# A change to a kernel

A Trainium2 kernel in raw Bass. Each change is traced through the code before it is run; then its result is given, and at the end why.

## The inputs

From the reference program:

~~~python
kernel_name = 'mk_gnn_ffn_d2_gnn_r16_f707b8'
~~~

The reference program's inputs, by name, type and shape:

~~~text
x: float32 [3125, 256]
src: int32 [100000]
dst: int32 [100000]
edge_attr_64: float32 [100000, 64]
L0_gnn_W1: float32 [320, 512]
L0_gnn_b1: float32 [512]
L0_gnn_W2: float32 [512, 256]
L0_gnn_b2: float32 [256]
L0_ffn_gate_w: float32 [256, 16]
L0_ffn_gate_b: float32 [16]
L0_ffn_w1: float32 [16, 256, 512]
L0_ffn_w2: float32 [16, 256, 512]
L0_ffn_w3: float32 [16, 512, 256]
L1_gnn_W: float32 [256, 256]
L1_gnn_b: float32 [256]
L1_ffn_attention_mask: float32 [8, 1, 1, 256]
L1_ffn_wr: float32 [256, 1]
L1_ffn_br: float32 [1]
L1_ffn_w1: float32 [256, 1024]
L1_ffn_b1: float32 [1024]
L1_ffn_w2: float32 [1024, 256]
L1_ffn_b2: float32 [256]
~~~

## The kernel

This version passes the check below. Parts that the changes do not touch are left out, as marked.

~~~python
from contextlib import ExitStack
import concourse.bass as bass
from concourse import mybir
ALU = mybir.AluOpType
ACT = mybir.ActivationFunctionType
AX = mybir.AxisListType
F32 = mybir.dt.float32
BF16 = mybir.dt.bfloat16
F16 = mybir.dt.float16
I32 = mybir.dt.int32
U32 = mybir.dt.uint32
N = 3125
NT = 25
D = 256
NE = 100000
E0 = 782
EL = NE - 127 * E0
EC = 784
CH = 782
SL = 1848
SLP = 1920
NSB = SLP // 128
NB8 = SL // 8
KT = 44
KR = 126
GE = 1024
NG = 98
NQ = NG + NT - 1
LASTROW = (NE - GE) // 8
PADS = NG * GE - NE
RA = 8
G_ALL = 24
DB = 6
NX = 16
HID = 512
NS = 64
SC = 1024
PADNODE = 4095
YS = 1024.0
KEEP = 1561
NR = 13
LNEPS = 1e-5
NW = 3
LANE0 = (0, 22, 43)
RG = 4
NAB = 8
AB0 = 2
NEV = 4
OHR = 8
ABANK = (5, 7, 1)
SUM_AT, SQ_AT, XT_AT, PART_AT = 4, 20, 41, 47
NCS = EC // 8
OHS = ((0, 9), (9, 18), (18, NT))
G0 = 4
HB = 28600
SHIFTS = (27, 23, 19, 15, 11, 7, 3, 0)
GROUPS = [list(range(a, min(a + 4, NT))) for a in range(0, NT, 4)]
COMB = [list(range(a, min(a + 2, NT))) for a in range(0, NT, 2)]
NSY = 3
NYV = 8
GROUPS3 = [list(range(a, min(a + 4, NR))) for a in range(0, NR, 4)]
NGR = len(GROUPS)
PASSES = [list(range(0, 10)), list(range(10, 19)), list(range(19, 25))]
PAIRS = [[p[i:i + 2] for i in range(0, len(p), 2)] for p in PASSES]
ALL_PAIRS = [pr for p in PAIRS for pr in p]
NP_ = len(ALL_PAIRS)
TBANK = [7] * 10 + [7, 0, 1]
OBANK = [3] * 5 + [6] * 5 + [6, 2, 7]
RS1 = 1
RS2 = RS1 + NGR
RS3 = RS2 + len(COMB)
(V_CST, V_DF, V_NM0, V_IDX, V_YIDX, V_SHIFT0, V_COLS, V_M, V_SLOT, V_SLOT1, V_SLOT2, V_EI, V_IDS, V_DEG, V_DINV, V_TWO, V_RID,
 V_GID, V_SID) = range(1, 20)
P_STA, P_CNT, P_ROW, P_POS, P_CW, P_IDS, P_TWO, P_RID = range(1, 9)
A_CNT, A_EXP, A_CW, A_DEG = range(1, 5)
class Cut:
    def __init__(self, arena, at=0):
        self.arena, self.at = arena, at
    def __call__(self, shape, dt=F32):
        n = 1
        for s in shape:
            n *= s
        words = n if dt not in (BF16, F16) else (n + 1) // 2
        assert self.at + words <= HB, (self.at, words)
        v = self.arena[:, self.at:self.at + words]
        self.at += words
        if dt in (BF16, F16):
            v = v.bitcast(dt)[:, 0:n]
        elif dt != F32:
            v = v.bitcast(dt)
        if len(shape) == 2:
            v = v.rearrange("p (a b) -> p a b", b=shape[1])
        elif len(shape) == 3:
            v = v.rearrange("p (a b c) -> p a b c", b=shape[1], c=shape[2])
        return v
class Lane:
    def __init__(self, e):
        self.e, self.got, self.n, self.at = e, {}, {}, None
    def wait_ge(self, sem, val):
        if val > self.got.get(sem.name, 0):
            self.e.wait_ge(sem, val)
            self.got[sem.name] = val
    def done(self, ins, sem):
        ins.then_inc(sem, 1)
        self.n[sem.name] = self.n.get(sem.name, 0) + 1
        self.at = (sem, self.n[sem.name])
        return self.at
    def hold(self):
        if self.at:
            self.wait_ge(*self.at)
def bc(ap, axis, n):
    v = ap.unsqueeze(axis)
    shape = list(v.shape)
    shape[axis] = n
    return v.broadcast_to(shape)
def row(v):
    return v.rearrange("(a n) -> a n", a=1)
def lane_slot(i):
    return LANE0[i % NW] + i // NW
def accumulator(n, i):
    if n == 0:
        return i // 2, i % 2
    if n == 1:
        return (5 + i // 2, i % 2) if i < 4 else ((i - 4) // 2, i % 2)
    return 3 + i // 2, i % 2
def y_rows(k):
    return min(KR * (k + 1), NT * 128)
def part_slot(h):
    return PART_AT + 4 * h // 3
def before_slot(i, q):
    return G0 + ((NB8 - G0) * (4 * i + q)) // (4 * NS)
def program(nc, x, src, dst, attr, gW1, gb1, gW2, gb2, gate_w, gate_b, ew1, ew2, ew3,
            cW, cb, amask, wr, br, fw1, fb1, fw2, fb2, out):
    ctx = ExitStack()
    with ctx:
        def sb(name, shape, dt=F32):
            return ctx.enter_context(nc.sbuf_tensor(name, shape, dt))
        def sem(name):
            return ctx.enter_context(nc.semaphore(name))
        def sems(name, n):
            return [sem(f"{name}{i}") for i in range(n)]
        PS = [ctx.enter_context(nc.psum_tensor(f"ps{i}", [128, 512], F32)) for i in range(8)]
        X = sb("X", [128, NT, D])
        XB = sb("XB", [128, NT, D])
# ... lines 145 to 163 left out
        cbr = sb("cbr", [128, D])
        wrr = sb("wrr", [128, D])
        brr = sb("brr", [128, 1])
        fb1c = sb("fb1c", [128, 8])
        fb2r = sb("fb2r", [128, D])
        CB = sb("CB", [128, SLP], BF16)
        BB = sb("BB", [128, SLP], BF16)
# ... lines 171 to 209 left out
        tab = sb("tab", [128, 8, 15], I32)
        late = sb("late", [128, NR])
        slo = sb("slo", [128, EC], BF16)
        shi = sb("shi", [128, EC], BF16)
# ... lines 214 to 218 left out
        xt_d = nc.dram_tensor("xt_scr", [NT * 128, D], F32).ap()
        y2_d = nc.dram_tensor("y2_scr", [NT * 256, D], F32).ap()
        a_d = nc.dram_tensor("a_scr", [SL * 75 * 128], F16).ap()
        xh_d = nc.dram_tensor("xh_scr", [NT * 128, D], F32).ap()
        x3_d = nc.dram_tensor("x3_scr", [NT * 128, D], F32).ap()
        y_d = nc.dram_tensor("y_scr", [NT * 128, 512], F16).ap()
        dc_d = nc.dram_tensor("dc_scr", [CH * 128], I32).ap()
        sc_d = nc.dram_tensor("sc_scr", [CH * 128], I32).ap()
        cnt_d = nc.dram_tensor("cnt_scr", [SLP], F32).ap()
# ... lines 228 to 257 left out
        TOP = HB - 3 * SLP
# ... lines 259 to 270 left out
        CT = ca([2, 512])
# ... lines 272 to 275 left out
        HT = ca([2, 4, 512])
# ... lines 277 to 279 left out
        def part_of(g, c):
            n = 128 * len(GROUPS[g])
            if c < 2:
                return part[:, 1024 * g + n * c:1024 * g + n * c + n]
            return XB[:, GROUPS[g][0]:GROUPS[g][-1] + 1, :].rearrange("p t d -> p (t d)")[:, n * (c - 2):n * (c - 1)]
        ca = Cut(arena, mlp_end)
        idb = ca([NT, 2], BF16)
        M = ca([NX, NT, 2], BF16)
# ... lines 288 to 333 left out
        cz = ca([2, D])
        jk = ca([D])
        wsum = ca([NT])
        wm = ca([NT])
        ca = Cut(arena)
        XT3 = ca([2, 2, 512])
        HT3 = ca([8, 512])
        xg = ca([NR, D])
        ohr = ca([8, 128, 4], BF16)
        x3g = ca([NR, D])
        yz = ca([2, D])
        cmp3 = ca([15, NT], BF16)
# ... lines 346 to 358 left out
        pl = ca([NT], I32)
        hi1 = ca([NT, NR], BF16)
        rid = ca([NT, 2 * NR], BF16)
        ids = ca([NR])
        gid = ca([NR], U32)
        sid = ca([NR], U32)
        wg = ca([NR])
        p3 = pos3.rearrange("p a b -> p (a b)")
        assert ca.at <= KT * 256 + NT * 256
# ... lines 368 to 375 left out
        ld_e1, ld_e2, ld_e3 = sems("ld_e1_", NW), sems("ld_e2_", NW), sems("ld_e3_", NW)
        ld_xs = sems("ld_xs", 4)
        st_ys = sems("st_ys", 4)
        ld_g = sems("ld_g", RG)
        ld_ab = sems("ld_ab", NAB)
        st_x3, st_out, st_fin = sem("st_x3"), sem("st_out"), sem("st_fin")
        ld_xg = sems("ld_xg", len(GROUPS3))
        g_iota = sem("g_iota")
        (a_part, a_seg, a_cry, a_sum, a_sq, a_rs, a_xh0, a_xt, a_ct, a_ht, a_xh1, a_xt1, a_once, a_cols, a_xT, a_silu, a_adj,
# ... lines 385 to 393 left out
        (p_once, p_drel, p_seg, p_part, p_deg, p_xt, p_tp, p_hid, p_out, p_gt, p_gm, p_xT, p_h1, p_h2, p_y,
         p_cols, p_adj, p_k, p_t3, p_conv, p_tot, p_xt3, p_h3, p_y3) = (sem("p_" + n) for n in (
            "once", "drel", "seg", "part", "deg", "xt", "tp", "hid", "out", "gt", "gm", "xT", "h1", "h2", "y",
            "cols", "adj", "k", "t3", "conv", "tot", "xt3", "h3", "y3"))
        def sync_program(eng):
# ... lines 399 to 410 left out
            for k in range(NQ):
# ... lines 412 to 449 left out
                if k == 30:
                    eng.dma_start(cbr[:, :], row(cb).broadcast_to([128, D])).then_inc(ld_w1, 16)
                    eng.dma_start(wrr[:, :], wr.rearrange("d o -> o d").broadcast_to([128, D])).then_inc(ld_w1, 16)
                if k == 32:
                    eng.dma_start(brr[:, :], br.rearrange("(a n) -> a n", a=1).broadcast_to([128, 1])).then_inc(ld_w1, 16)
                    eng.dma_start(fb1c[:, :], fb1.rearrange("(c p) -> p c", p=128), allow_slow_non_contiguous=True).then_inc(ld_w1, 16)
                    eng.dma_start(fb2r[:, :], row(fb2).broadcast_to([128, D])).then_inc(ld_w1, 16)
# ... lines 457 to 490 left out
            def adjacency_out(m):
                n = min(16, SL - 16 * m)
                e.wait_ge(a_adj, 4 * m + n // 4)
                eng.dma_start(a_d[m * 16 * 75 * 128:(m * 16 + n) * 75 * 128].rearrange("(s p b) -> p s b", p=75, b=128),
                              ev[0:75, m % NEV, 0:n, :]).then_inc(st_A[m % NEV], 16)
# ... lines 496 to 512 left out
            for i in range(NS + 1):
                while i < NS and 2 * (m + 1) <= before_slot(i, 0):
                    adjacency_out(m)
                    m += 1
                if i and i - 1 + NW < NS:
                    expert_weights(i - 1 + NW)
                if i == NS - 2:
# ... lines 520 to 537 left out
            def y_out(g):
                a, b = COMB[g][0], COMB[g][-1] + 1
                if g >= NSY:
                    e.wait_ge(st_y[g % NSY], 16 * (g // NSY))
                e.wait_ge(v_yl, b)
                eng.dma_start(y_d[a * 128:b * 128, :].rearrange("(t p) d -> p t d", p=128), yhl[:, a:b, :]).then_inc(st_y[g % NSY], 16)
# ... lines 544 to 557 left out
            e.wait_ge(st_out, 16 * (NP_ + 2))
            e.wait_ge(st_fin, 16 * NR)
        def pool_program(eng):
            e = Lane(eng)
            def iota(ap, pattern, sem_, base=0, cm=0):
                eng.iota(ap, pattern=pattern, base=base, channel_multiplier=cm,
                         allow_small_or_imprecise_dtypes=True).then_inc(sem_, 1)
# ... lines 565 to 585 left out
            iota(tab[:, 7, :], [[1, 15]], g_iota, base=1)
            iota(late[:, :], [[128, NR]], g_iota, cm=1)
            eng.memset(onesb[:, :], 1.0).then_inc(g_iota, 1)
            e.wait_ge(v_once, V_IDX)
            e.wait_ge(st_dc, 96)
            for into, frm in ((Dg, dc_d), (Sg, sc_d)):
                for k in range(NSB):
                    e.wait_ge(p_seg, 30 + 3 * (k + NSB * (into is Sg)))
                    eng.indirect_dma_start(into[:, k, :], None, frm.rearrange("(i c) -> i c", c=128),
                                           bass.IndirectOffsetOnAxis(ap=cidx[:, k:k + 1], axis=0)).then_inc(ld_DS, 16)
            def tokens(i):
                m = lane_slot(i)
                e.wait_ge(v_once, V_IDS)
                e.wait_ge(st_xt, 16 * NGR)
                e.wait_ge(p_xT, i - 3)
                eng.indirect_dma_start(xsb[:, i % 4, :], None, xt_d,
                                       bass.IndirectOffsetOnAxis(ap=tok_in[:, m:m + 1], axis=0)).then_inc(ld_xs[i % 4], 16)
            for i in range(4):
                tokens(i)
            for i in range(NS):
                if i + 4 < NS:
                    tokens(i + 4)
                m = lane_slot(i)
                e.wait_ge(v_yb, i + 1)
                eng.indirect_dma_start(
                    y2_d, bass.IndirectOffsetOnAxis(ap=tok_out[:, m:m + 1], axis=0), yb[:, i % 4, :], None,
                    bounds_check=NT * 256 - 1, oob_is_err=False).then_inc(st_ys[i % 4], 16)
            for k in range(KT):
                for g in range((y_rows(k) - 1) // 256 + 1):
                    e.wait_ge(st_y[g % NSY], 16 * (g // NSY + 1))
                e.wait_ge(p_k, k - NYV + 1)
                for i in range(NEV):
                    e.wait_ge(st_A[i], 16 * len(range(i, (SL + 15) // 16, NEV)))
                eng.indirect_dma_start(yv[0:KR, k, :], None, y_d[0:y_rows(k), :],
                                       bass.IndirectOffsetOnAxis(ap=yidx[0:KR, k:k + 1], axis=0)).then_inc(ld_yv[k % NYV], 16)
            def results(g):
                a, b = g[0], g[-1] + 1
                e.wait_ge(v_res, b)
                eng.dma_start(xh_d[a * 128:b * 128, :].rearrange("(t p) d -> p t d", p=128), XB[:, a:b, :]).then_inc(st_x3, 16)
                eng.dma_start(x3_d[a * 128:b * 128, :].rearrange("(t p) d -> p t d", p=128), X[:, a:b, :]).then_inc(st_x3, 16)
                f = min(b, NT - 1)
                if a < f:
                    eng.dma_start(out[a * 128:f * 128, :].rearrange("(t p) d -> p t d", p=128), X[:, a:f, :]).then_inc(st_out, 16)
                if b == NT:
                    for i, j in ((0, 48), (48, N - (NT - 1) * 128)):
                        eng.dma_start(out[(NT - 1) * 128 + i:(NT - 1) * 128 + j, :], X[i:j, NT - 1, :]).then_inc(st_out, 16)
            for pr in ALL_PAIRS:
                results(pr)
            def pull(r, into, frm, sem_):
                e.wait_ge(v_once, V_GID)
                e.wait_ge(st_x3, 16 * 2 * NP_)
                e.wait_ge(p_k, KT * len(PASSES))
                eng.indirect_dma_start(into[:, r, :], None, frm,
                                       bass.IndirectOffsetOnAxis(ap=gid[:, r:r + 1], axis=0)).then_inc(sem_, 16)
            for r in range(NR):
                pull(r, xg, xh_d, ld_xg[r // 4])
            for r in range(NR):
                e.wait_ge(p_h3, 2 * r + 1)
                pull(r, x3g, x3_d, ld_xg[r // 4])
            for r in range(NR):
                e.wait_ge(v_y, r + 1)
                e.wait_ge(v_once, V_SID)
                e.wait_ge(st_out, 16 * (NP_ + 2))
                eng.indirect_dma_start(
                    out, bass.IndirectOffsetOnAxis(ap=sid[:, r:r + 1], axis=0), x3g[:, r, :], None,
                    bounds_check=N - 1, oob_is_err=False).then_inc(st_fin, 16)
        def scalar_program(eng):
            e = Lane(eng)
            eng.dma_start(X[:, 0:NT - 1, :], x[0:(NT - 1) * 128, :].rearrange("(t p) d -> p t d", p=128)).then_inc(ld_x, 16)
            e.wait_ge(v_pad, 3)
            for a, b in ((0, 48), (48, N - (NT - 1) * 128)):
                eng.dma_start(X[a:b, NT - 1, :], x[(NT - 1) * 128 + a:(NT - 1) * 128 + b, :]).then_inc(ld_x, 16)
            def normalize(t, sem_):
                eng.activation(XB[:, t, :], X[:, t, :], ACT.Identity, bias=nm[:, t:t + 1],
                               scale=rs[:, t:t + 1]).then_inc(sem_, 1)
            def x_turned(t):
                e.wait_ge(p_xt, t + 1)
                eng.activation(XB[:, t, :], PS[7][:, 0:256], ACT.Identity).then_inc(a_xt, 1)
            def parts_out(*units):
                for u in units:
                    e.wait_ge(p_part, units[-1] + 1)
                    e.wait_ge(a_xt, GROUPS[u // 4][-1] + 1)
                    eng.activation(part_of(u // 4, u % 4), PS[u % 4][:, 0:128 * len(GROUPS[u // 4])], ACT.Identity).then_inc(a_part, 1)
            e.wait_ge(v_goff, 2)
            for m in range(NQ):
                if m == 13:
                    e.wait_ge(p_once, P_CNT)
                    for q in range(4):
                        ins = eng.activation(counts[0:1, 480 * q:480 * q + 480], PS[q][0:1, 0:480], ACT.Identity)
                    ins.then_inc(a_once, 1)
                if XT_AT + 1 <= m < XT_AT + 1 + NT:
                    x_turned(m - XT_AT - 1)
                for u in range(4 * NGR):
                    if m == part_slot(2 * u + 1) + 1 and u % 4 != 2:
                        parts_out(*((u,) if u % 4 < 2 else (u - 1, u)))
                window = eng.value_load(hqi[0:1, m:m + 1], min_val=0, max_val=NT - 1)
                e.wait_ge(p_seg, m + 1)
                if m + 1 < NQ:
                    eng.activation(carry[:, m % 2, :], PS[4 + m % 3][:, 0:65], ACT.Identity,
                                   scale=keep[:, m + 1:m + 2]).then_inc(a_cry, 1)
                e.wait_ge(a_seg, m)
                eng.activation(agg[:, bass.ds(window, 1), :].rearrange("p a b -> p (a b)"), PS[4 + m % 3][:, 0:65],
                               ACT.Identity).then_inc(a_seg, 1)
                for t in range(2 * (m - SUM_AT), min(2 * (m - SUM_AT) + 2, NT)):
                    if t >= 0:
                        e.wait_ge(ld_x, 48)
                        eng.activation(XB[:, t, :], X[:, t, :], ACT.Identity, scale=1.0 / D,
                                       accum_out=mv[:, t, 0:1]).then_inc(a_sum, 1)
                for t in range(2 * (m - SQ_AT), min(2 * (m - SQ_AT) + 2, NT)):
                    if t >= 0:
                        e.wait_ge(v_once, V_NM0)
                        e.wait_ge(a_sum, t + 1)
                        eng.activation(XB[:, t, :], X[:, t, :], ACT.Square, bias=nm[:, t:t + 1],
                                       accum_out=mv[:, t, 1:2]).then_inc(a_sq, 1)
                if m == SQ_AT + 13:
                    e.wait_ge(a_sq, NT)
                    eng.activation(rs[:, :], mv[:, :, 1], ACT.Sqrt, bias=epsc[:, 0:1], scale=1.0 / D).then_inc(a_rs, 1)
                if XT_AT - 1 <= m < XT_AT - 1 + NT:
                    e.wait_ge(v_once, V_SHIFT0)
                    normalize(m - XT_AT + 1, a_xh0)
            def turned(gi):
                if gi < NGR:
                    n = 128 * len(GROUPS[gi])
                    e.wait_ge(p_tp, gi + 1)
                    e.wait_ge(p_hid, 4 * (gi - 1))
                    e.wait_ge(v_agg, gi + 1)
                    eng.activation(CT[0:64, gi % 2, 0:n], PS[7][0:64, 0:n], ACT.Identity).then_inc(a_ct, 1)
            def gate_in(gi, c):
                if 0 <= gi < NGR:
                    n = 128 * len(GROUPS[gi])
                    e.wait_ge(p_gt, 2 * gi + c + 1)
                    if gi:
                        e.wait_ge(p_gm, GROUPS[gi][0])
                    eng.activation(XT1[:, c, 0:n], PS[c][:, 0:n], ACT.Identity).then_inc(a_xt1, 1)
            def relu(gi, c):
                if gi < NGR:
                    n = 128 * len(GROUPS[gi])
                    e.wait_ge(v_hp, 4 * gi + c + 1)
                    eng.activation(HT[:, gi % 2, c, 0:n], HT[:, gi % 2, c, 0:n], ACT.Relu,
                                   bias=b1g[:, c:c + 1]).then_inc(a_ht, 1)
# ... lines 726 to 748 left out
            for h in range(2):
                to = (CB, BB)[h]
                for q in range(4):
                    n = min(512, SLP - 512 * q)
                    e.wait_ge(p_cols, 4 * h + q + 1)
                    eng.activation(to[:, 512 * q:512 * q + n], PS[4 + q % 2][:, 0:n], ACT.Identity).then_inc(a_cols, 1)
            e.wait_ge(p_once, P_CW)
            eng.activation(cWT[:, :, :], PS[7][:, :].rearrange("p (a b) -> p a b", b=256), ACT.Identity).then_inc(a_once, 1)
            def tokens_turned(i):
                e.wait_ge(p_xT, i + 1)
                e.wait_ge(p_h2, i - 1)
                eng.activation(xT[:, i % 2, :], PS[4][:, 0:256], ACT.Identity).then_inc(a_xT, 1)
            def adjacency(first, end):
                for h in range(2 * first, 2 * end):
                    m = h // 4
                    e.wait_ge(p_adj, h + 1)
                    if m >= NEV:
                        e.wait_ge(st_A[m % NEV], 16 * (m // NEV))
                    eng.activation(ev[0:75, m % NEV, 4 * (h % 4):4 * (h % 4) + 4, :],
                                   PS[ABANK[h % 3]][0:75, :].rearrange("p (s b) -> p s b", b=128),
                                   ACT.Identity).then_inc(a_adj, 1)
# ... lines 770 to 780 left out
            eng.activation(dinv[:, :], dinv[:, :], ACT.Sqrt).then_inc(a_once, 1)
            for gi, g in enumerate(COMB):
                a, b = g[0], g[-1] + 1
                e.wait_ge(v_ag2, b)
# ... lines 785 to 787 left out
                for t in g:
# ... lines 789 to 791 left out
                    e.wait_ge(p_h2, NS)
                    eng.activation(yhl[:, t, 0:256], XB[:, t, :], ACT.Identity, scale=YS).then_inc(a_yh, 1)
            for q, pr in enumerate(ALL_PAIRS):
                a, b, n = pr[0], pr[-1] + 1, 128 * len(pr)
                for t in pr:
                    e.wait_ge(v_ev, t + 1)
                    eng.activation(XB[:, t, :], XB[:, t, :], ACT.Identity, scale=dinv[:, t:t + 1]).then_inc(a_scl, 1)
                e.wait_ge(p_t3, q + 1)
                if q > 1:
# ... lines 801 to 807 left out
                for t in pr:
                    normalize(t, a_xh3)
            def selected_turned(gi):
                n = 128 * len(GROUPS3[gi])
                for c in range(2):
                    e.wait_ge(p_xt3, 2 * gi + c + 1)
                    e.wait_ge(p_h3, 8 * (gi - 1))
                    e.wait_ge(p_k, KT * len(PASSES))
                    eng.activation(XT3[:, gi % 2, c, 0:n], PS[c][:, 0:n], ACT.Identity).then_inc(a_xt3, 1)
            selected_turned(0)
            for gi, g in enumerate(GROUPS3):
                n = 128 * len(g)
                for c in range(8):
                    e.wait_ge(p_h3, 8 * gi + c + 1)
                    if gi:
                        e.wait_ge(p_y3, GROUPS3[gi - 1][-1] + 1)
                    eng.activation(HT3[:, c, 0:n], PS[3 + c % 2][:, 0:n], ACT.Gelu_apprx_tanh,
                                   bias=fb1c[:, c:c + 1]).then_inc(a_h3, 1)
                if gi + 1 < len(GROUPS3):
                    selected_turned(gi + 1)
        def vector_program(eng):
            e = Lane(eng)
            def own(ins):
                e.done(ins, v_own)
            def stats(t, sem_):
                e.hold()
                own(eng.bn_stats(st6[:, t, :], X[:, t, :]))
                e.hold()
                e.done(eng.bn_aggr(mv[:, t, :], st6[:, t, :]), sem_)
            def shift(a, b, sem_):
                e.hold()
                own(eng.reciprocal(rs[:, a:b], rs[:, a:b]))
                e.hold()
                e.done(eng.scalar_tensor_tensor(nm[:, a:b], mv[:, a:b, 0], -1.0, rs[:, a:b], ALU.mult, ALU.mult), sem_)
# ... lines 842 to 867 left out
            e.hold()
            e.done(eng.tensor_scalar(goff, tmp, 128.0, float(LASTROW), ALU.mult, ALU.min), v_goff)
            own(eng.tensor_scalar(sel[0:NG, :], tmp[0:NG, :], iop[0:NG, 0:1], None, ALU.is_equal))
            e.done(eng.tensor_copy(Df[0:NG, :], Di[0:NG, :]), v_once)
# ... lines 872 to 882 left out
            def chunks_begun(k):
                e.wait_ge(g_iota, 6)
                e.wait_ge(p_seg, k // 5)
                e.done(eng.tensor_scalar(flags[0:NG, k % 5, :], io16j[0:NG, :], cst[0:NG, k:k + 1], None, ALU.is_ge), v_cmp)
            for k in range(3):
                chunks_begun(k)
            def columns_one():
                e.wait_ge(g_iota, G_ALL)
                e.wait_ge(ld_cnt, 32)
                own(eng.tensor_tensor(us1[:, :], cnt128[:, :], ioj[:, :], ALU.subtract))
                own(eng.tensor_scalar(sp2, spread[:, :], 0.0, None, ALU.is_ge))
                e.hold()
                own(eng.scalar_tensor_tensor(spread[:, :], spread[:, :], 2.0, sp2, ALU.is_le, ALU.mult))
                own(eng.tensor_scalar(n75[:, :], us1[:, :], 75.0, -75.0, ALU.mult, ALU.add))
                e.done(eng.tensor_scalar(cidx[:, :], cnt128[:, :], -1.0, None, ALU.add), v_once)
            def rows_of_y():
                e.wait_ge(p_once, P_ROW)
                own(eng.scalar_tensor_tensor(nod[0:KR, :], PS[2][0:KR, 0:KT], -3.0, nod[0:KR, :], ALU.mult, ALU.add))
                e.hold()
                e.done(eng.tensor_scalar(yidx[0:KR, :], nod[0:KR, :], float(NT * 128 - 1), None, ALU.min), v_once)
            def sources():
                e.wait_ge(ld_src, 48)
                own(eng.tensor_scalar(s1, srci, 7, None, ALU.logical_shift_right))
                own(eng.tensor_scalar(s2, srci, 127, None, ALU.bitwise_and))
                e.hold()
                own(eng.tensor_copy(slo[:, :], s2))
                own(eng.tensor_copy(shi[:, :], s1))
            def rest_one(k):
                s, a = k % DB, k % RA
                e.wait_ge(ld_ring[k % RA], 16 * (k // RA + 1))
                e.wait_ge(ld_ring[(k + 1) % RA], 16 * ((k + 1) // RA + 1))
                e.wait_ge(p_seg, k - DB + 2)
                e.done(eng.tensor_tensor(r1f[:, s:s + 2, :, :], ringf[:, a:a + 2, :, :], ringb[:, a:a + 2, :, :, 1],
                                         ALU.subtract), v_r1)
# ... lines 917 to 962 left out
            def both_parts(gi, c):
                if gi < NGR:
                    n = 128 * len(GROUPS[gi])
                    e.wait_ge(p_hid, 4 * gi + c + 1)
                    e.wait_ge(a_part, 4 * gi + c + 1)
                    if gi > 1:
                        e.wait_ge(p_out, GROUPS[gi - 2][-1] + 1)
                    e.done(eng.tensor_tensor(HT[:, gi % 2, c, 0:n], PS[3 + c % 2][:, 0:n], part_of(gi, c), ALU.add), v_hp)
# ... lines 971 to 1062 left out
            e.hold()
            own(eng.tensor_scalar(ei[:, :], io64f[:, :], float(NX - 1), None, ALU.min))
            e.hold()
            own(eng.tensor_tensor(newx[:, 1:NS], ei[:, 1:NS], ei[:, 0:NS - 1], ALU.not_equal))
# ... lines 1067 to 1083 left out
            def onehots(g):
                e.wait_ge(a_cols, 8)
                e.wait_ge(p_adj, 2 * (g - OHR + 1))
                o = 4 * (g % OHR)
                cols = [c[:, 8 * g:8 * g + 8].rearrange("p (g r) -> p g r", r=2) for c in (CB, BB)]
                own(eng.tensor_tensor(ohc[:, o:o + 4, :, :], bc(iob2[:, 0:75, :], 1, 4), bc(cols[0], 2, 75), ALU.is_equal))
                e.done(eng.tensor_tensor(ohb[:, o:o + 4, :, :], bc(iob2[:, :, :], 1, 4), bc(cols[1], 2, 128), ALU.is_equal),
                       v_onehot)
            made = [0]
            def make_until(n):
                while made[0] < min(n, NB8):
                    onehots(made[0])
                    made[0] += 1
            def count_step(c):
                if c < NCS:
                    e.wait_ge(p_deg, c - 3)
                    o = 4 * (c % 4)
                    own(eng.tensor_tensor(ohh[:, o:o + 4, :, :], bc(iob2[:, 0:NT, :], 1, 4),
                                          bc(shi[:, 8 * c:8 * c + 8].rearrange("p (g r) -> p g r", r=2), 2, NT), ALU.is_equal))
                    e.done(eng.tensor_tensor(ohl[:, o:o + 4, :, :], bc(iob2[:, :, :], 1, 4),
                                             bc(slo[:, 8 * c:8 * c + 8].rearrange("p (g r) -> p g r", r=2), 2, 128),
                                             ALU.is_equal), v_ohl)
# ... lines 1106 to 1167 left out
            def conv_pair(q):
                pr = ALL_PAIRS[q]
                e.wait_ge(ld_w1, 16 * 5)
                e.wait_ge(p_conv, pr[-1] + 1)
                for i, t in enumerate(pr):
                    e.hold()
                    own(eng.tensor_tensor(cz[:, i, :], PS[OBANK[q]][:, 256 * i:256 * i + 256], cbr[:, :], ALU.add))
# ... lines 1175 to 1179 left out
                for t in pr:
                    e.wait_ge(a_xh3, t + 1)
                    e.hold()
                    own(eng.tensor_tensor_reduce(out=jk, in0=XB[:, t, :], in1=wrr[:, :], scale=1.0, scalar=0.0,
                                                 op0=ALU.mult, op1=ALU.add, accum_out=wsum[:, t:t + 1]))
                    e.done(eng.tensor_tensor(X[:, t, :], X[:, t, :], XB[:, t, :], ALU.add), v_res)
            q = 0
            for n in range(len(PASSES)):
# ... lines 1188 to 1192 left out
                e.hold()
                for i, t in enumerate(PASSES[n]):
                    b, h = accumulator(n, i)
                    e.wait_ge(v_yl, t + 1)
# ... lines 1197 to 1201 left out
            e.hold()
            own(eng.tensor_scalar(wsum, wsum, brr[:, 0:1], None, ALU.add))
            e.hold()
            own(eng.tensor_copy(wm, wsum))
            own(eng.tensor_scalar(jk[:, 0:1], padc[:, :], -1.0, 1.0, ALU.mult, ALU.add))
            own(eng.tensor_scalar(jk[:, 1:2], padc[:, :], -3.0e38, None, ALU.mult))
            def pads_last(ap):
                e.hold()
                own(eng.scalar_tensor_tensor(ap[:, NT - 1:NT], ap[:, NT - 1:NT], jk[:, 0:1], jk[:, 1:2], ALU.mult, ALU.add))
            pads_last(wm)
            e.wait_ge(g_iota, G_ALL)
            for r in range(7):
                own(eng.tensor_scalar(tab[:, r, :], tab[:, 7, :], SHIFTS[r], None, ALU.logical_shift_left))
            e.hold()
            e.done(eng.tensor_scalar(vv, wm, 0.0, 0.0, ALU.is_ge, ALU.add, accum_out=cnt3[:, 0:1]), v_cnt3)
            e.wait_ge(p_tot, 1)
            own(eng.tensor_scalar(one[:, 2:3], PS[5][:, 0:1], float(KEEP), None, ALU.is_lt))
# ... lines 1219 to 1225 left out
            own(eng.memset(thr, 0))
            for r, sh in enumerate(SHIFTS):
                n = 15 if r < 7 else 7
                e.hold()
# ... lines 1230 to 1235 left out
                own(eng.tensor_scalar(hit[:, 0:n], PS[5][:, 0:n], one[:, 1:2], 0.0, ALU.is_ge, ALU.add,
                                      accum_out=one[:, 3:4]))
                e.hold()
                own(eng.tensor_copy(cand[:, 0:1], one[:, 3:4]))
                e.hold()
                own(eng.tensor_scalar(cand[:, 0:1], cand[:, 0:1], sh, None, ALU.logical_shift_left))
                e.hold()
                own(eng.tensor_tensor(thr, thr, cand[:, 0:1], ALU.bitwise_or))
            e.hold()
            own(eng.tensor_tensor(one[:, 4:5], thr.bitcast(F32), one[:, 0:1], ALU.mult))
            e.hold()
            own(eng.tensor_scalar(two[:, 0:NT], wm, one[:, 4:5], None, ALU.is_gt))
            e.done(eng.tensor_scalar(two[:, NT:2 * NT], wm, one[:, 4:5], None, ALU.is_equal), v_once)
            e.wait_ge(p_once, P_TWO)
            for i in range(2):
                own(eng.tensor_tensor_scan(inc3[:, i, :], ones[:, 0:NT], PS[6][:, i * NT:(i + 1) * NT], 0.0,
                                           ALU.mult, ALU.add))
            e.hold()
            own(eng.tensor_tensor(p3, inc3.rearrange("p a b -> p (a b)"), PS[6][:, 0:2 * NT], ALU.subtract))
            e.hold()
            own(eng.tensor_tensor(p3, p3, PS[5][:, 0:2 * NT], ALU.add))
            own(eng.tensor_scalar(one[:, 5:6], inc3[:, 0, NT - 1:NT], -1.0, float(KEEP), ALU.mult, ALU.add))
            e.hold()
            own(eng.scalar_tensor_tensor(keepm, pos3[:, 1, :], one[:, 5:6], two[:, NT:2 * NT], ALU.is_lt, ALU.mult))
            e.hold()
            own(eng.tensor_tensor(keepm, keepm, two[:, 0:NT], ALU.add))
            own(eng.scalar_tensor_tensor(vv, pos3[:, 1, :], one[:, 5:6], pos3[:, 0, :], ALU.min, ALU.add))
            e.hold()
            own(eng.scalar_tensor_tensor(vv, keepm, -4096.0, vv, ALU.mult, ALU.add))
            e.hold()
            own(eng.tensor_scalar(posi, vv, 4096.0, None, ALU.add))
            own(eng.memset(rlo, 0.0))
            e.hold()
            own(eng.tensor_scalar(pl, posi, 127, None, ALU.bitwise_and))
            e.hold()
            own(eng.tensor_copy(rlo[:, 0:NT], pl))
            own(eng.tensor_scalar(rhi, posi, 7, None, ALU.logical_shift_right))
            e.hold()
            for c in range(4):
                own(eng.tensor_tensor(ohr[:, 2 * c:2 * c + 2, :, :], bc(iob4[:, :, :], 1, 2),
                                      bc(rlo[:, 8 * c:8 * c + 8].rearrange("p (g r) -> p g r", r=4), 2, 128), ALU.is_equal))
            own(eng.tensor_tensor(hi1, bc(rhi, 2, NR), bc(io16[:, 0:NR], 1, NT), ALU.is_equal))
            e.hold()
            own(eng.tensor_scalar(rid[:, :, 0:NR], hi1, iop[:, 0:1], None, ALU.mult))
            e.done(eng.tensor_tensor(rid[:, :, NR:2 * NR], hi1, bc(iob25[:, :], 2, NR), ALU.mult), v_once)
            e.wait_ge(p_once, P_RID)
            own(eng.tensor_copy(ids, PS[2][:, 0:NR]))
            e.hold()
            own(eng.scalar_tensor_tensor(ids, PS[2][:, NR:2 * NR], 128.0, ids, ALU.mult, ALU.add))
            e.hold()
            e.done(eng.tensor_copy(gid, ids), v_once)
            own(eng.tensor_scalar(late[:, :], late[:, :], float(KEEP), 100000.0, ALU.is_ge, ALU.mult))
            e.hold()
            e.done(eng.tensor_tensor(sid, ids, late[:, :], ALU.add), v_once)
            for r in range(NR):
                e.wait_ge(ld_xg[r // 4], 16 * len(GROUPS3[r // 4]))
                e.hold()
                own(eng.tensor_tensor_reduce(out=jk, in0=xg[:, r, :], in1=wrr[:, :], scale=1.0, scalar=0.0,
                                             op0=ALU.mult, op1=ALU.add, accum_out=wg[:, r:r + 1]))
                e.hold()
                own(eng.tensor_scalar(wg[:, r:r + 1], wg[:, r:r + 1], brr[:, 0:1], None, ALU.add))
            for gi, g in enumerate(GROUPS3):
                for r in g:
                    e.wait_ge(p_y3, r + 1)
                    e.hold()
                    own(eng.tensor_tensor(yz[:, r % 2, :], PS[(5, 6, 2, 7)[r % 4]][:, 0:256], fb2r[:, :], ALU.add))
                    e.wait_ge(ld_xg[gi], 32 * len(g))
                    e.hold()
                    e.done(eng.scalar_tensor_tensor(x3g[:, r, :], yz[:, r % 2, :], wg[:, r:r + 1], x3g[:, r, :],
                                                    ALU.mult, ALU.add), v_y)
        def tensor_program(eng):
            e = Lane(eng)
            e.wait_ge(v_cmp, 1)
            eng.matmul(PS[7][:, 0:NQ], ones[0:NG, :], cmpg[0:NG, :], start=True, stop=True).then_inc(p_once, 1)
            e.wait_ge(v_once, V_DF)
            for hf in range(2):
                for r in range(4):
                    ins = eng.matmul(PS[4 + hf][:, r * NQ:(r + 1) * NQ], Dr[:, 4 * hf + r, :], sel[0:NG, :], start=True, stop=True)
                ins.then_inc(p_drel, 1)
            def chunks_of_slots(k):
                e.wait_ge(v_cmp, k + 2)
                for q in range(4):
                    ins = eng.matmul(PS[q][0:1, 0:480], ones16[0:NG, 0:1], flags[0:NG, k % 5, 480 * q:480 * q + 480],
                                     start=(k == 0), stop=(k == 7))
                if k == 7:
                    ins.then_inc(p_once, 1)
            for k in range(3):
                chunks_of_slots(k)
            def x_turned(t):
                e.wait_ge(a_xh0, t + 1)
                e.wait_ge(a_xt, t)
                e.wait_ge(v_goff, 1)
                eng.transpose(PS[7][:, 0:128], XB[:, t, 0:128], ident[:, :])
                eng.transpose(PS[7][:, 128:256], XB[:, t, 128:256], ident[:, :]).then_inc(p_xt, 1)
            def x_part(h):
                u, i = h // 2, h % 2
                g, c = GROUPS[u // 4], u % 4
                e.wait_ge(v_once, V_YIDX)
                e.wait_ge(ld_w0, 16 * 7)
                e.wait_ge(a_xt, g[-1] + 1)
                e.wait_ge(a_part, u - 3)
                ins = eng.matmul(PS[c][:, 0:128 * len(g)], w1b[:, i, c * 128:(c + 1) * 128],
                                 XB[:, g[0]:g[-1] + 1, i * 128:(i + 1) * 128], start=(i == 0), stop=(i == 1))
                if i:
                    ins.then_inc(p_part, 1)
            for m in range(NQ):
                z, s, k = PS[4 + m % 3], m % DB, m // 2
                e.wait_ge(v_lo, k + 1)
                e.wait_ge(v_oh, k + 1)
                e.wait_ge(a_seg, m - 2)
                for r in range(8):
                    hot = oh[:, 2 * s + r // 4, :, r % 4]
                    eng.matmul(z[:, 0:65], hot, lo[:, s, r, :], start=(r == 0), stop=False)
                    e.wait_ge(v_r1, k + 1)
                    eng.matmul(z[:, 0:64], hot, r1b[:, s, r, :, 1], start=False, stop=False)
                    e.wait_ge(ld_ring[m % RA], 16 * (m // RA + 1))
                    ins = eng.matmul(z[:, 0:64], hot, ringb[:, m % RA, r, :, 1], start=False, stop=(m == 0 and r == 7))
                if m:
                    e.wait_ge(a_cry, m)
                    ins = eng.matmul(z[:, 0:65], ident[:, :], carry[:, (m - 1) % 2, :], start=False, stop=True)
                ins.then_inc(p_seg, 1)
                if m % 2 and 3 <= m < 13:
                    chunks_of_slots(m // 2 + 2)
                if m == 29:
# ... lines 1360 to 1368 left out
            def turn(bank, tiles, src_of, parts, sem_):
                for j, t in enumerate(tiles):
                    ins = eng.transpose(PS[bank][0:parts, j * 128:(j + 1) * 128], src_of(t), ident[:, :])
                ins.then_inc(sem_, 1)
            def turned(gi):
                if gi < NGR:
                    e.wait_ge(v_agg, gi + 1)
                    e.wait_ge(a_ct, gi)
                    turn(7, GROUPS[gi], lambda t: agg[:, t, 0:64], 64, p_tp)
            def gate_in(gi, c):
                if 0 <= gi < NGR:
                    e.wait_ge(a_xh1, GROUPS[gi][-1] + 1)
                    e.wait_ge(a_xt1, 2 * gi + c - 1)
                    turn(c, GROUPS[gi], lambda t: XB[:, t, c * 128:(c + 1) * 128], 128, p_gt)
            def hidden(gi, c):
                if gi < NGR:
                    n, s = 128 * len(GROUPS[gi]), gi % 2
                    e.wait_ge(v_hp, 4 * gi + c - 1)
                    e.wait_ge(a_part, 4 * NGR)
                    e.wait_ge(a_ct, gi + 1)
                    eng.matmul(PS[3 + c % 2][:, 0:n], w1a[:, c * 128:(c + 1) * 128], CT[0:64, s, 0:n], start=True,
                               stop=True).then_inc(p_hid, 1)
            turned(0)
            for gi in range(NGR + 2):
# ... lines 1393 to 1398 left out
                if 0 < gi <= NGR:
                    g, s = GROUPS[gi - 1], (gi - 1) % 2
                    for j, t in enumerate(g):
                        z = PS[2 + 3 * (t % 2)][:, 0:256]
                        e.wait_ge(v_x1, t - 1)
# ... lines 1404 to 1417 left out
                if 0 <= gi - 2 < NGR:
                    g = GROUPS[gi - 2]
                    e.wait_ge(v_lg, gi - 2)
                    for j, t in enumerate(g):
                        for c in range(2):
                            e.wait_ge(a_xt1, 2 * (gi - 2) + c + 1)
# ... lines 1424 to 1434 left out
            for h in range(2):
                for q in range(4):
                    e.wait_ge(a_cols, 4 * h + q - 1)
                    for k in range(4 * q, min(4 * q + 4, NSB)):
                        ins = eng.transpose(PS[4 + q % 2][:, 128 * (k % 4):128 * (k % 4) + 128], (Cf, Bf)[h][:, k, :], ident[:, :])
                    ins.then_inc(p_cols, 1)
# ... lines 1441 to 1446 left out
            ins.then_inc(p_once, 1)
            for q, (a, b) in enumerate(OHS):
                e.wait_ge(v_once, (V_SLOT, V_SLOT1, V_SLOT2)[q])
                for t in range(a, b):
                    for j in range(2):
                        ins = eng.matmul(PS[2][:, 0:128].rearrange("p (c m) -> p c m", c=2), ohs[:, t, :, j],
                                         mov.rearrange("p (c t) m j -> p t c m j", c=2)[:, t, :, :, j],
                                         start=(t == 0 and j == 0), stop=(t == NT - 1 and j == 1))
            ins.then_inc(p_once, 1)
            def tokens_turned(i):
                e.wait_ge(ld_xs[i % 4], 16 * (i // 4 + 1))
                e.wait_ge(a_xT, i)
                e.wait_ge(a_cols, 8)
                eng.transpose(PS[4][:, 0:128], xsb[:, i % 4, 0:128], ident[:, :])
                eng.transpose(PS[4][:, 128:256], xsb[:, i % 4, 128:256], ident[:, :]).then_inc(p_xT, 1)
            def adjacency(first, end):
                for g in range(first, end):
                    e.wait_ge(a_once, A_CW)
                    e.wait_ge(v_onehot, g + 1)
                    for x_ in range(2):
                        h = 2 * g + x_
                        e.wait_ge(a_adj, h - 2)
                        for r in range(4 * x_, 4 * x_ + 4):
                            o = 4 * (g % OHR) + r // 2
                            ins = eng.matmul(PS[ABANK[h % 3]][0:75, 128 * (r % 4):128 * (r % 4) + 128], ohc[:, o, :, r % 2],
                                             ohb[:, o, :, r % 2], start=True, stop=True)
                        ins.then_inc(p_adj, 1)
            def count(c):
                if c < NCS:
                    e.wait_ge(v_ohl, c + 1)
                    for r in range(8):
                        o = 4 * (c % 4) + r // 2
                        ins = eng.matmul(PS[3][:, 0:NT], ohl[:, o, :, r % 2], ohh[:, o, :, r % 2],
                                         start=(c == 0 and r == 0), stop=(c == NCS - 1 and r == 7))
                    ins.then_inc(p_deg, 1)
            adjacency(0, G0)
# ... lines 1483 to 1521 left out
            def conv_turn(q):
                pr = ALL_PAIRS[q]
                e.wait_ge(a_scl, pr[-1] + 1)
                e.wait_ge(v_ev, PASSES[0 if q < 5 else 1 if q < 10 else 2][-1] + 1)
                e.wait_ge(a_ct2, q)
                for c in range(2):
                    for j, t in enumerate(pr):
                        ins = eng.transpose(PS[TBANK[q]][:, c * 256 + j * 128:c * 256 + (j + 1) * 128],
                                            XB[:, t, c * 128:(c + 1) * 128], ident[:, :])
                ins.then_inc(p_t3, 1)
            def conv_mm(q):
                pr = ALL_PAIRS[q]
                e.wait_ge(a_ct2, q + 1)
                if q:
                    e.wait_ge(v_x3, ALL_PAIRS[q - 1][-1] + 1)
                for j, t in enumerate(pr):
                    for c in range(2):
                        ins = eng.matmul(PS[OBANK[q]][:, 256 * j:256 * j + 256], CT2[:, q % 2, c, j * 128:(j + 1) * 128],
                                         cWT[:, c, :], start=(c == 0), stop=(c == 1))
                    ins.then_inc(p_conv, 1)
            e.wait_ge(a_adj, SL // 4)
            e.wait_ge(v_yb, NS)
            for n, tiles in enumerate(PASSES):
                for k in range(KT):
                    o = n * KT + k
                    e.wait_ge(ld_ab[o % NAB], 16 * (o // NAB + 1))
                    e.wait_ge(ld_yv[k % NYV], 16 * (k // NYV + 1))
                    for i, t in enumerate(tiles):
                        b, h = accumulator(n, i)
                        if n == 1 and i > 3:
                            e.wait_ge(v_ev, 6)
                        if n == 2:
                            e.wait_ge(v_x3, 10)
                            e.wait_ge(v_ev, 10 if i < 4 else 12)
                        z = PS[b][:, 256 * h:256 * h + 256]
                        lhs = ab[0:KR, (o + AB0) % NAB, i * 128:(i + 1) * 128]
                        eng.matmul(z, lhs, yv[0:KR, k, 0:256], start=(k == 0 and h == 0), stop=False)
                        ins = eng.matmul(z, lhs, yv[0:KR, k, 256:512], start=False,
                                         stop=(k == KT - 1 and (h == 1 or i == len(tiles) - 1)))
                    ins.then_inc(p_k, 1)
                    if n and k % 8 == 3 and k < KT - 4:
                        conv_turn(5 * (n - 1) + k // 8)
                    if n and k % 8 == 7 and k < KT - 4:
                        conv_mm(5 * (n - 1) + k // 8)
            for q in range(10, NP_):
                conv_turn(q)
                conv_mm(q)
            def total(r):
                n = 1 if r == 0 else 15 if r < 8 else 7
                e.wait_ge(v_cnt3, r + 1)
                e.wait_ge(v_ev, NT)
                eng.matmul(PS[5][:, 0:n], ones[:, :], cnt3[:, 0:n], start=True, stop=True).then_inc(p_tot, 1)
            for r in range(9):
                total(r)
            e.wait_ge(v_once, V_TWO)
            eng.matmul(PS[5][:, 0:2 * NT], tri[:, :], two, start=True, stop=True)
            eng.matmul(PS[6][:, 0:2 * NT], ones[:, :], two, start=True, stop=True).then_inc(p_once, 1)
            e.wait_ge(v_once, V_RID)
            e.wait_ge(v_x3, NT)
            for t in range(NT):
                ins = eng.matmul(PS[2][:, 0:2 * NR], ohr[:, t // 4, :, t % 4], rid[:, t, :], start=(t == 0), stop=(t == NT - 1))
            ins.then_inc(p_once, 1)
            def selected_turned(gi):
                g = GROUPS3[gi]
                e.wait_ge(a_ct2, NP_)
                e.wait_ge(ld_f, 32)
                e.wait_ge(a_xt3, 2 * gi)
                for c in range(2):
                    for j, r in enumerate(g):
                        e.wait_ge(ld_xg[r // 4], 16 * len(GROUPS3[r // 4]))
                        ins = eng.transpose(PS[c][:, j * 128:(j + 1) * 128], xg[:, r, c * 128:(c + 1) * 128], ident[:, :])
                    ins.then_inc(p_xt3, 1)
            selected_turned(0)
            for gi, g in enumerate(GROUPS3):
                n, s = 128 * len(g), gi % 2
                for c in range(8):
                    z = PS[3 + c % 2]
                    e.wait_ge(a_h3, 8 * gi + c - 1)
                    for i in range(2):
                        e.wait_ge(a_xt3, 2 * gi + i + 1)
                        ins = eng.matmul(z[:, 0:n], f1[:, i, c * 128:(c + 1) * 128], XT3[:, s, i, 0:n], start=(i == 0), stop=(i == 1))
                    ins.then_inc(p_h3, 1)
                if gi + 1 < len(GROUPS3):
                    selected_turned(gi + 1)
                for j, r in enumerate(g):
                    z = PS[(5, 6, 2, 7)[r % 4]][:, 0:256]
                    e.wait_ge(v_y, r - 3)
                    e.wait_ge(v_once, V_SID)
                    for c in range(8):
                        e.wait_ge(a_h3, 8 * gi + c + 1)
                        ins = eng.matmul(z, HT3[:, c, j * 128:(j + 1) * 128], f2[:, c, :], start=(c == 0), stop=(c == 7))
                    ins.then_inc(p_y3, 1)
        block = ctx.enter_context(nc.Block())
        block.sync(sync_program)
        block.gpsimd(pool_program)
        block.scalar(scalar_program)
        block.vector(vector_program)
        block.tensor(tensor_program)
_INS = ["x", "src", "dst", "edge_attr_64", "L0_gnn_W1", "L0_gnn_b1", "L0_gnn_W2", "L0_gnn_b2", "L0_ffn_gate_w",
        "L0_ffn_gate_b", "L0_ffn_w1", "L0_ffn_w2", "L0_ffn_w3", "L1_gnn_W", "L1_gnn_b", "L1_ffn_attention_mask",
        "L1_ffn_wr", "L1_ffn_br", "L1_ffn_w1", "L1_ffn_b1", "L1_ffn_w2", "L1_ffn_b2"]
_OUTS = [((3125, 256), "float32")]
def kernel(**inputs):
    import numpy as _np
    import concourse.bacc as _bacc
    from concourse import mybir as _mybir
    from concourse.bass_utils import run_bass_kernel_spmd as _run
    nc = _bacc.Bacc("TRN2", target_bir_lowering=False, num_devices=1)
    arrays, args = {}, []
    for name in _INS:
        a = _np.ascontiguousarray(inputs[name])
        arrays[f"in_{name}_dram"] = a
        args.append(nc.dram_tensor(f"in_{name}_dram", a.shape, _mybir.dt.from_np(a.dtype), kind="ExternalInput").ap())
    for i, (shape, dtype) in enumerate(_OUTS):
        args.append(nc.dram_tensor(f"out_{i}_dram", shape, _mybir.dt.from_np(_np.dtype(dtype)), kind="ExternalOutput").ap())
    program(nc, *args)
    r = _run(nc, [arrays], core_ids=[0])
    return r.results[0]["out_0_dram"]
~~~

## The check

Each version is built for the chip and then run in the instruction-level simulator with its race detector on. The run must end, and the outputs must be finite and agree with the reference within bounds. A version can fail by a data race, a semaphore race, a deadlock, NaN or inf, wrong values, a read of memory that it has not written, or a refusal by the build. The simulator fills memory that was never written with NaN and refuses most reads of bytes that still belong to an earlier tile.

## Change 1, to the kernel above

~~~diff
--- before.py
+++ after.py
@@ -58,7 +58,8 @@
 COMB = [list(range(a, min(a + 2, NT))) for a in range(0, NT, 2)]
 NSY = 3
 NYV = 8
-GROUPS3 = [list(range(a, min(a + 4, NR))) for a in range(0, NR, 4)]
+GROUPS3 = [[0]] + [list(range(a, a + 4)) for a in range(1, NR, 4)]
+IN3 = [gi for gi, g in enumerate(GROUPS3) for _ in g]
 NGR = len(GROUPS)
 PASSES = [list(range(0, 10)), list(range(10, 19)), list(range(19, 25))]
 PAIRS = [[p[i:i + 2] for i in range(0, len(p), 2)] for p in PASSES]
@@ -637,18 +638,38 @@
                 e.wait_ge(p_k, KT * len(PASSES))
                 eng.indirect_dma_start(into[:, r, :], None, frm,
                                        bass.IndirectOffsetOnAxis(ap=gid[:, r:r + 1], axis=0)).then_inc(sem_, 16)
-            for r in range(NR):
-                pull(r, xg, xh_d, ld_xg[r // 4])
-            for r in range(NR):
-                e.wait_ge(p_h3, 2 * r + 1)
-                pull(r, x3g, x3_d, ld_xg[r // 4])
-            for r in range(NR):
+            def selected(r):
+                pull(r, xg, xh_d, ld_xg[IN3[r]])
+            def residual(r):
+                pull(r, x3g, x3_d, ld_xs[IN3[r]])
+            def result(r):
                 e.wait_ge(v_y, r + 1)
                 e.wait_ge(v_once, V_SID)
                 e.wait_ge(st_out, 16 * (NP_ + 2))
                 eng.indirect_dma_start(
                     out, bass.IndirectOffsetOnAxis(ap=sid[:, r:r + 1], axis=0), x3g[:, r, :], None,
                     bounds_check=N - 1, oob_is_err=False).then_inc(st_fin, 16)
+            for r in range(5):
+                selected(r)
+            e.wait_ge(p_h3, 6)
+            residual(0)
+            for j in range(4):
+                e.wait_ge(p_h3, 9 + 2 * j)
+                selected(5 + j)
+                e.wait_ge(p_h3, 10 + 2 * j)
+                residual(1 + j)
+            result(0)
+            for r in range(1, 5):
+                result(r)
+                residual(r + 4)
+            for j in range(4):
+                e.wait_ge(p_h3, 17 + 2 * j)
+                selected(9 + j)
+            for r in range(5, 9):
+                result(r)
+                residual(r + 4)
+            for r in range(9, NR):
+                result(r)
         def scalar_program(eng):
             e = Lane(eng)
             eng.dma_start(X[:, 0:NT - 1, :], x[0:(NT - 1) * 128, :].rearrange("(t p) d -> p t d", p=128)).then_inc(ld_x, 16)
@@ -1288,7 +1309,7 @@
             e.hold()
             e.done(eng.tensor_tensor(sid, ids, late[:, :], ALU.add), v_once)
             for r in range(NR):
-                e.wait_ge(ld_xg[r // 4], 16 * len(GROUPS3[r // 4]))
+                e.wait_ge(ld_xg[IN3[r]], 16 * len(GROUPS3[IN3[r]]))
                 e.hold()
                 own(eng.tensor_tensor_reduce(out=jk, in0=xg[:, r, :], in1=wrr[:, :], scale=1.0, scalar=0.0,
                                              op0=ALU.mult, op1=ALU.add, accum_out=wg[:, r:r + 1]))
@@ -1299,7 +1320,7 @@
                     e.wait_ge(p_y3, r + 1)
                     e.hold()
                     own(eng.tensor_tensor(yz[:, r % 2, :], PS[(5, 6, 2, 7)[r % 4]][:, 0:256], fb2r[:, :], ALU.add))
-                    e.wait_ge(ld_xg[gi], 32 * len(g))
+                    e.wait_ge(ld_xs[gi], 16 * (NS // 4 + len(g)))
                     e.hold()
                     e.done(eng.scalar_tensor_tensor(x3g[:, r, :], yz[:, r % 2, :], wg[:, r:r + 1], x3g[:, r, :],
                                                     ALU.mult, ALU.add), v_y)
@@ -1588,7 +1609,7 @@
                 e.wait_ge(a_xt3, 2 * gi)
                 for c in range(2):
                     for j, r in enumerate(g):
-                        e.wait_ge(ld_xg[r // 4], 16 * len(GROUPS3[r // 4]))
+                        e.wait_ge(ld_xg[IN3[r]], 16 * len(GROUPS3[IN3[r]]))
                         ins = eng.transpose(PS[c][:, j * 128:(j + 1) * 128], xg[:, r, c * 128:(c + 1) * 128], ident[:, :])
                     ins.then_inc(p_xt3, 1)
             selected_turned(0)
@@ -1601,9 +1622,11 @@
                         e.wait_ge(a_xt3, 2 * gi + i + 1)
                         ins = eng.matmul(z[:, 0:n], f1[:, i, c * 128:(c + 1) * 128], XT3[:, s, i, 0:n], start=(i == 0), stop=(i == 1))
                     ins.then_inc(p_h3, 1)
-                if gi + 1 < len(GROUPS3):
-                    selected_turned(gi + 1)
+                if gi == 0:
+                    selected_turned(1)
                 for j, r in enumerate(g):
+                    if j == 2 and gi + 1 < len(GROUPS3):
+                        selected_turned(gi + 1)
                     z = PS[(5, 6, 2, 7)[r % 4]][:, 0:256]
                     e.wait_ge(v_y, r - 3)
                     e.wait_ge(v_once, V_SID)
~~~

### Trace

1. Hunks in order.
 - Constants: `GROUPS3` becomes `[[0]] + [list(range(a, a + 4)) for a in range(1, NR, 4)]`, and `IN3` is new.
 - `pool_program` tail: the loops of pulls and results become `selected`, `residual` and `result` in an interleaved order. It touches xg, x3g, out, `ld_xg`, `ld_xs`, `p_h3`, `v_y` and `st_fin`.
 - Vector, gate loop: the wait index becomes `IN3[r]`.
 - Vector, output loop: the wait moves from `ld_xg[gi]` to `ld_xs[gi]` with value `16 * (NS // 4 + len(g))`.
 - Tensor `selected_turned`: the wait index becomes `IN3[r]`.
 - Tensor group loop: `selected_turned(gi + 1)` moves inside the `j` loop at `j == 2`, except for gi = 0. It touches PS[0], PS[1] and `p_xt3`.

2. Groups. NR = 13, and range(1, 13, 4) gives 1, 5, 9. So `GROUPS3` is [0], [1..4], [5..8], [9..12], and `IN3` is [0,1,1,1,1,2,2,2,2,3,3,3,3]. There are still four groups, so `sems("ld_xg", len(GROUPS3))` gives four semaphores. Group widths n are 128, 512, 512, 512, which fit XT3's and HT3's last dimension of 512 and one 2 KiB bank.

3. Do the reused `ld_xs` counts fit? `tokens(i)` increments `ld_xs[i % 4]` by 16 for i = 0..63, which is 16 times each, or 256. `residual(0)` brings `ld_xs[0]` to 272, and 16*(16+1) = 272. Groups 1 to 3 add four each: 16*(16+4) = 320. The last token gathers are waited for at 16*(i//4+1) = 256 by the tensor engine, long before. The new waits are for the full total, so no partial sum of several DMAs can meet them. `ld_xg[g]` now carries xg pulls only: 16, 64, 64, 64. The counts agree.

4. Tensor and Scalar, first trips. `selected_turned(0)` needs `ld_xg[0]` >= 16, met by `selected(0)`. Group 0 raises `p_h3` to 8, with Scalar raising `a_h3` behind it. Then `selected_turned(1)` needs `a_xt3` >= 2 and `ld_xg[1]` >= 64, met by selected 1..4, which Pool issues before any new wait. Scalar runs its `selected_turned(1)` after group 0's eight Gelus: `p_xt3` 3 and 4 arrive. The r = 0 output product into PS[5] waits for `v_y` >= -3, which is nothing, and raises `p_y3` to 1. Group 1 needs `a_xt3` 3 and 4, and Scalar's Gelus for it need `p_y3` >= 1. `p_h3` reaches 16. No cycle so far on these two engines.

5. Is the moved `selected_turned(gi + 1)` safe on PS[0] and PS[1]? For gi = 1, j = 2, `e.wait_ge(a_xt3, 2 * gi)` with argument 2 requires 4, so Scalar has drained both banks. Scalar's matching turn follows group 1's Gelus. The two outputs before it, r = 1 and r = 2, need `v_y` >= -2 and -1, and their `a_h3` waits top out at 16, which Scalar reaches without the new transposes. XT3's slot 0 is rewritten after `p_h3` >= 8. That closes.

6. Pool in order. After selected 0..4 it waits for `p_h3` >= 6 and issues `residual(0)`. For j = 0..3 it waits for 9, 10, 11, 12, 13, 14, 15, 16, issuing selected 5..8 and residual 1..4. All of these are reached by step 4. The next call is `result(0)`, whose first line is `e.wait_ge(v_y, r + 1)`, that is `v_y` >= 1. Behind it in program order come result 1..4 with residual 5..8, and only then `selected(9 + j)` for j = 0..3.

7. Who raises `v_y` to 1, and can it get there? The printed increment is Vector's `scalar_tensor_tensor(x3g[:, r, :], ...)` in `for gi, g in enumerate(GROUPS3)`. That loop stands after the gate loop `for r in range(NR):`. The gate loop is not split by the change. It runs all 13 trips first, each with `e.wait_ge(ld_xg[IN3[r]], 16 * len(GROUPS3[IN3[r]]))`.
 - r = 0: `ld_xg[0]` >= 16, met.
 - r = 1..4: `ld_xg[1]` >= 64, met.
 - r = 5..8: `ld_xg[2]` >= 64, met once Pool passes `p_h3` 15.
 - r = 9: `ld_xg[3]` >= 64. Its four increments come from selected 9..12.
 In step 6 those pulls stand behind `result(0)`, which waits for `v_y` >= 1. Vector gives `v_y` its first increment only after trip 12 of the gate loop.

8. Can `Lane.wait_ge` drop either wait? It skips only when the value is at or below what that engine already waited for on that semaphore. `ld_xg[3]` has not been waited for by Vector before r = 9, and `v_y` has not been waited for by Pool before `result(0)`. Both are emitted. The old code's 32*len(g) total over xg and x3g pulls left no room for another source of `ld_xg[3]`, and `v_y` was waited for as r + 1, so its count starts at zero. Parts of `pool_program` are left out, but the printed tail is complete from the first `selected` on.

9. The cycle is therefore Vector at `ld_xg[3]` >= 64, Pool at `v_y` >= 1. The tensor engine also stops: r = 3 needs `v_y` >= 0, r = 4 needs `v_y` >= 1. Scalar waits for `p_h3` 17, and Sync for `st_fin` at 16*13 = 208. The Trainium skill's hang page names this class, an unsatisfiable set of semaphore waits.

10. Does a race come earlier? `pull` keeps `v_once` V_GID, `st_x3` and `p_k`, so xg and x3g are filled under the same arena gates. V_GID comes after P_RID, and `ohr` has been read by then. Each x3g and xg row is written once by one DMA. `residual` keeps a gate on `p_h3`. `result(r)` waits for `v_y`, V_SID and `st_out`. The first Vector read of x3g is never reached. Nothing in these lines is unordered.

11. Weighing. The regrouping, the counts and the moved transposes hold. The Pool reorder puts the last four xg pulls behind a result which the unsplit Vector gate loop cannot produce until those pulls land. This holds on every schedule and involves printed lines only. The forecast is that the run stops with Pool, Vector, Tensor, Scalar and Sync all waiting.

Verdict before the run: it deadlocks (chance of passing: 3 in 100).

### Result

The version deadlocked.

~~~text
DeadlockException: Deadlock detected!
simulate(): machine quiescent with 40 timeline(s) still parked — deadlock:
  Core 0: DVE waits for PL, PL waits for DVE.
  The program has branches, so an instruction said to be still to come may never run.
  Core 0: DVE is stuck at I-16553 (EventSemaphore, just before kernel.py:1314): ld_xg3 (Sem171) is 0 and must be >= 64. PL I-8655 (DMACopy, kernel.py:639) would add 16, but comes 20 instructio
~~~

## Trying a fix

Steps 7 and 9 found this: DVE, in the unsplit gate loop, is the party at `ld_xg3` 0 of 64; PL's pulls at line 639 stand behind `result(0)`. The message is cut after "20 instructio". Gates must run per group, since `p_h3` 17 itself needs `v_y`.

~~~diff
--- before.py
+++ after.py
@@ -1309,12 +1309,12 @@
             e.hold()
             e.done(eng.tensor_tensor(sid, ids, late[:, :], ALU.add), v_once)
-            for r in range(NR):
-                e.wait_ge(ld_xg[IN3[r]], 16 * len(GROUPS3[IN3[r]]))
-                e.hold()
-                own(eng.tensor_tensor_reduce(out=jk, in0=xg[:, r, :], in1=wrr[:, :], scale=1.0, scalar=0.0,
-                                             op0=ALU.mult, op1=ALU.add, accum_out=wg[:, r:r + 1]))
-                e.hold()
-                own(eng.tensor_scalar(wg[:, r:r + 1], wg[:, r:r + 1], brr[:, 0:1], None, ALU.add))
             for gi, g in enumerate(GROUPS3):
+                for r in g:
+                    e.wait_ge(ld_xg[gi], 16 * len(g))
+                    e.hold()
+                    own(eng.tensor_tensor_reduce(out=jk, in0=xg[:, r, :], in1=wrr[:, :], scale=1.0, scalar=0.0,
+                                                 op0=ALU.mult, op1=ALU.add, accum_out=wg[:, r:r + 1]))
+                    e.hold()
+                    own(eng.tensor_scalar(wg[:, r:r + 1], wg[:, r:r + 1], brr[:, 0:1], None, ALU.add))
                 for r in g:
                     e.wait_ge(p_y3, r + 1)
~~~

Group 0 now raises `v_y` to 1 with `ld_xg[0]` alone, and group 1 raises it to 5. That frees results 0 to 4 and `p_h3` 17 to 23, so the last pulls land before group 3's gates. Each gate still precedes its output, with `hold` between them. The remaining risk is an ordering in left-out lines or on the reused `ld_xs`, whose totals of 272 and 320 agree. Chance of passing: 88 in 100.

The patched version passed the check.

The run confirms that the cycle is gone and nothing else showed; it was not on a chip. The patch cures the fault and keeps Pool's order; it gives up gates running ahead of earlier groups' outputs. "Gates must run per group" is too strong: pulls before `result(0)` without the `p_h3` 17 to 23 waits would also break the cycle. "With `ld_xg[0]` alone" holds for Vector's gates; `selected_turned(1)`, ahead of `p_y3` 1, needs `ld_xg[1]`.

## Why change 1 failed

The deciding rule comes from the code: each engine runs its own list in order, so a wait holds back everything behind it. In the first kernel the same gate loop was harmless, because Pool issued all 13 xg pulls before any `v_y` wait. The Trainium skill's hang page lists unsatisfiable semaphore waits as a cause of hangs, so a chip would hang too (not run).

The trace in hindsight. The trace's forecast was right. Step 7 decided it, with step 6 supplying Pool's order; both rest on printed lines and hold. The message confirms the semaphore, the value and both engines. Step 10 found no race before the stop; the message names none, and the patched version, which keeps those lines, passed with the race detector on. The `ld_xs` reuse and the moved transposes are in the patched version as the change wrote them, and it passed with them.

To carry over. When a queue's DMAs are interleaved with waits on a consumer's progress, check whether that consumer, in its own program order, first waits for DMAs now placed behind those waits, especially in a loop over all items that was not split.
